# A change to a kernel

A Trainium2 kernel in raw Bass. Each change is traced through the code before it is run; then its result is given, and at the end why.

## The inputs

From the reference program:

~~~python
kernel_name = 'mk_seq_postln_d1_jaxref_r8_310f0e'
~~~

The reference program's inputs, by name, type and shape:

~~~text
L0_attn_x: float32 [16, 512, 128]
L0_attn_Wq: float32 [128, 128]
L0_attn_Wk: float32 [128, 128]
L0_attn_Wv: float32 [128, 128]
L0_attn_Wo: float32 [128, 128]
L0_attn_G1: float32 [128, 8]
L0_attn_G2: float32 [8, 128]
L0_attn_gamma: float32 [128]
L0_attn_beta: float32 [128]
L0_attn_theta: float32 [16, 1, 8]
L0_ffn_router_w: float32 [8, 128]
L0_ffn_rg: float32 [8, 128, 512]
L0_ffn_ru: float32 [8, 128, 512]
L0_ffn_rd: float32 [8, 512, 128]
L0_ffn_sg: float32 [128, 1024]
L0_ffn_su: float32 [128, 1024]
L0_ffn_sd: float32 [1024, 128]
~~~

## The kernel

This version passes the check below. Parts that the changes do not touch are left out, as marked.

~~~python
import concourse.bass as bass
from concourse import mybir
from contextlib import ExitStack
f32 = mybir.dt.float32
f32r = mybir.dt.float32r
bf16 = mybir.dt.bfloat16
i32 = mybir.dt.int32
u32 = mybir.dt.uint32
ALU = mybir.AluOpType
ACT = mybir.ActivationFunctionType
AX = mybir.AxisListType
P = 128
D = 128
B, S = 16, 512
NC = S // P
T = 64
NS = S // T - 1
H, HD = 16, 8
E, FR, FS = 8, 512, 1024
CAP = int(1.25 * B * S / E)
SLOTS = E * CAP
RW = D + 2
NT = B * S
NOWHERE = 4.0 * NT
CT = CAP // P
# ... lines 26 to 35 left out
def build(nc, x, wqk, wvg, g1t, g2, wo, gamma, beta, theta, rwt, rg, ru, rd, sg, su, sd, out):
# ... lines 37 to 39 left out
    with ctx:
        def sb(name, shape, dt=f32):
            return ctx.enter_context(nc.sbuf_tensor(name, shape, dt))
        def sem(name):
            return ctx.enter_context(nc.semaphore(name))
        xg_d = nc.dram_tensor("dispatched_rows", [SLOTS, RW], f32, kind="Internal").ap()
# ... lines 46 to 49 left out
        causal = sb("causal", [P, T])
        before = sb("before", [P, P], bf16)
        ones = sb("ones", [P, P], bf16)
        headmask = sb("headmask", [P, 2, 64])
        bits = sb("bits", [P, 8])
# ... lines 55 to 58 left out
        gam = sb("gam", [P, D])
        bet = sb("bet", [P, D])
        empty = sb("empty", [P, CT * RW])
        zeros = sb("zeros", [P, D])
        theta_s = sb("theta_s", [P, 2])
        phase = sb("phase", [P, 2])
        table = sb("table", [P, 2, S])
        rwt_s = sb("rwt_s", [P, E])
        wo_s = sb("wo_s", [P, D])
# ... lines 68 to 76 left out
        xhi = xgT_hi[:, 1, 0:2 * S].rearrange("p (i n) -> p i n", i=2)
        xlo = xgT_lo[:, 1, 0:2 * S].rearrange("p (i n) -> p i n", i=2)
        sq = sb("sq", [P, 2, S])
        QT = sb("QT", [P, 2, 2, 2, 2 * P])
        KT = sb("KT", [P, 2, 2, S])
        QM = sb("QM", [P, 2, 2, 2, 8, P])
        Kt = sb("Kt", [P, 2, NC, 256])
        VP = sb("VP", [P, 2, NC, 512])
        EM = sb("EM", [P, 2, 2, 8, T])
        SM = sb("SM", [P, NS, 128])
        oT = sb("oT", [P, 2, S])
        th = sb("th", [P, 2, S])
        y2 = sb("y2", [P, NC, D])
        pos_n = y2[:].rearrange("p c d -> p (c d)")
        wv = sb("wv", [P, NC, D])
        s1 = sb("s1", [P, NC, D])
        before_f, g1t_s, g2_s = wv[:, 0], s1[0:8, 0], s1[0:8, 1]
        x1 = sb("x1", [P, 2, NC, RW])
        x1T = sb("x1T", [P, S])
# ... lines 96 to 122 left out
        sf = sb("sf", [P, 2, S])
        xs = empty[:, 0:2 * S].rearrange("p (i c d) -> p i c d", i=2, c=NC)
        def flat(t):
            axes = "abcde"[:len(t.shape) - 1]
            return t[:].rearrange(f"p {' '.join(axes)} -> p ({' '.join(axes)})")
        xg = flat(QM)[:, 0:2 * CT * RW].rearrange("p (e j d) -> p e j d", e=2, j=CT)
        ye = flat(VP)[:, 0:2 * CT * D].rearrange("p (e j d) -> p e j d", e=2, j=CT)
        wraw = flat(QT).rearrange("p (e g n) -> p e g n", e=2, g=2)
        wd = flat(KT)[:, 0:2 * FR].rearrange("p (e f d) -> p e f d", e=2, f=FR // P)
        he = sb("he", [P, 2, FR // P, S])
        sraw = [flat(he)[:, 0:FS], flat(he)[:, FS:2 * FS]]
        hs = flat(he).rearrange("p (f n) -> p f n", n=S)
        ge = flat(QM)[:, 0:24 * P].rearrange("p (m k c d) -> p m k c d", m=3, k=2, c=NC)
        xc = flat(QM)[:, 24 * P:36 * P].rearrange("p (m c d) -> p m c d", m=3, c=NC)
        xo = flat(QM)[:, 36 * P:48 * P].rearrange("p (m c d) -> p m c d", m=3, c=NC)
        x1t = flat(QM)[:, 48 * P:52 * P].rearrange("p (c d) -> p c d", c=NC)
        y3 = [y2] + [flat(QM)[:, P * i:P * (i + 4)].rearrange("p (c d) -> p c d", c=NC) for i in (56, 60)]
        x1a = flat(QM)[:, 52 * P:56 * P].rearrange("p (c d) -> p c d", c=NC)
        expert = sb("expert", [P, 1])
        second = sb("second", [P, CT])
        goal = sb("goal", [P, CT])
        goal_i = sb("goal_i", [P, 2, CT], i32)
        w3 = [wv[:], s1[:], th[:, 0].rearrange("p (c d) -> p c d", c=NC)]
        mv3 = sb("mv3", [P, 3, NC, 2])
        minus_mean = sb("minus_mean", [P, 3, NC])
        rs3 = sb("rs3", [P, 3, NC])
        shift = sb("shift", [P, 3, NC])
        wts3 = sb("wts3", [P, 3, 2 * NC])
        EB2 = ctx.enter_context(nc.psum_tensor("energy_banks", [P, 2, 512], f32))
# ... lines 152 to 158 stand in the diff
        pe_vg = sem("vg_projected")
        pe_kt = sem("k_by_token")
        pe_E = sem("energies")
        pe_S = sem("state_summed")
        pe_av0 = sem("first_block_out")
        pe_av = sem("attention_out")
        pe_wo = sem("wo_projected")
        pe_x1T = sem("x1_transposed")
        pe_lg = sem("logits")
        pe_gt = sem("shared_gate")
        pe_up = sem("shared_up")
        pe_dn = sem("shared_down")
        a_x1h = sem("x1hi_ready"); v_x1l = sem("x1lo_ready"); a_sf = sem("shared_silu"); v_h = sem("shared_hidden"); v_xs = sem("shared_added")
        pe_pos = sem("positions")
        a_xhi = sem("xhi_ready"); a_silu = sem("silu_ready"); a_v = sem("v_ready"); a_th = sem("gate_ready")
        a_kt = sem("kt_ready"); a_out = sem("out_copied"); a_x1T = sem("x1T_ready"); a_tw = sem("route_tanh")
        v_xlo = sem("xlo_ready"); v_qk = sem("qk_turned"); v_mask = sem("energies_masked"); v_S = sem("state_masked")
        v_y = sem("gated"); v_bn = sem("stats"); v_ag = sem("moments"); v_ve = sem("variance_eps"); v_ln = sem("ln_steps")
        v_x1 = sem("x1_ready"); v_lg = sem("logits_copied"); v_rt = sem("route_steps"); v_M = sem("choices_ready")
        v_gap = sem("gap_ready"); v_slot = sem("slots_ready"); v_pos = sem("positions_read"); v_wts = sem("weights_ready")
        v_e0 = sem("first_expert_noted"); v_tok = sem("tokens_noted")
        v_M2 = sem("mean_square_steps"); v_P = sem("slot_steps")
        g_xb = sem("x_beta"); g_r1 = sem("rstd1"); g_r2 = sem("rstd2")
        g_sc = sem("rows_dispatched")
        g_qm = (sem("q_by_head_first"), sem("q_by_head_second"))
        sp_x1 = sem("sums_stored"); sp_rt = sem("route_stored"); xs_free = sem("sums_kept"); rt_free = sem("route_kept")
        e_ld = sem("expert_weights_loaded"); e_ldx = sem("expert_rows_loaded"); e_xT = sem("e_transposed"); e_gt = sem("e_gate"); e_gu = sem("e_up"); e_dn = sem("e_down")
        e_hi = sem("e_xhi"); e_lo = sem("e_xlo"); e_silu = sem("e_silu"); e_h = sem("e_hidden"); e_y = sem("e_copied")
        e_w = sem("e_weights_split"); s_ld = sem("shared_loaded"); s_w = sem("shared_split")
        y_fill = sem("expert_rows_cleared"); e_ix = sem("e_goal_steps"); e_goal = sem("e_goals")
        e_sc = (sem("e_scattered_even"), sem("e_scattered_odd"))
        m_ld = [sem(f"m_loaded{i}") for i in range(3)]; m_st = [sem(f"m_stored{i}") for i in range(3)]
        m_x1 = sem("m_x1_loaded"); m_x1a = sem("m_x1_to_add_loaded"); m_x1T = sem("m_x1_transposed"); m_a = sem("m_x1T_ready")
        m_z = sem("m_sums"); m_s = sem("m_shift"); m_w1 = sem("m_weighted"); m_w = sem("m_first_sums"); sp_x1b = sem("x1_stored")
        m_bn = sem("m_stats"); m_ag = sem("m_moments"); m_ve = sem("m_variance_eps"); m_r = sem("m_rstd"); m_o = sem("m_normed")
# ... lines 194 to 210 left out
        def position_bank(b):
            if no_ffn(b):
                return GB[:, 0:8 * NC]
            return SBK[:, P:P + 8 * NC]
        def stage2(eng, step):
            for e in range(E):
                step(e, e % 2)
        def stage3(eng, group):
            for g in range(6):
                group(g)
        def sums_of(g):
            return {0: (0, 1), 5: (-1, 0)}.get(g, (-1, 0, 1))
        block = ctx.enter_context(nc.Block())
# ... lines 224 to 233 stand in the diff
            sp.dma_start(sraw[0], sg).then_inc(s_ld, 16)
            sp.dma_start(sraw[1], su).then_inc(s_ld, 16)
            sp.dma_start(sd_s[:], sd.rearrange("(f p) d -> p f d", p=P)).then_inc(s_ld, 16)
            sp.wait_ge(c_pool, 1)
            sp.sem_inc(xs_free, 2)
            sp.sem_inc(rt_free, 2)
            def load_weights(e, par):
                sp.dma_start(wraw[:, par, 0], rg[e]).then_inc(e_ld, 16)
                sp.dma_start(wraw[:, par, 1], ru[e]).then_inc(e_ld, 16)
                sp.dma_start(wd[:, par], rd[e].rearrange("(f p) d -> p f d", p=P)).then_inc(e_ld, 16)
            def load_rows(e, par):
                sp.dma_start(xg[:, par], xg_r[e]).then_inc(e_ldx, 16)
            xg_r = xg_d.rearrange("(e p j) d -> e p j d", e=E, p=P)
            fill_r = yd_d.rearrange("(b p j) d -> b p j d", b=B, p=P)
            def step(b, par):
                if within(b, 0, B - 1):
                    sp.dma_start(fill_r[b], zeros[:].unsqueeze(1).broadcast_to([P, 2 * NT // (B * P), D])).then_inc(y_fill, 16)
                if within(b, 0, 13):
                    need(sp, ld_x, 16 * (b + 2))
                    need(sp, pe_xT, b + 1)
                    need(sp, g_xb, b + 1)
                    sp.dma_start(xin[:, par], x_v[b + 2]).then_inc(ld_x, 16)
                if (FIRST_LATE + 2 <= b < B or b == B + 1):
                    need(sp, v_x1, 4 * (b - 1))
                    sp.dma_start(x1_d[b - 2].rearrange("p (c d) -> p c d", c=NC), x1[:, par, :, 0:D]).then_inc(sp_x1b, 16)
                    need(sp, sp_x1b, 16 * min(b - 2 - FIRST_LATE + 1, LATE))
                def keep_sum(q):
                    need(sp, v_xs, q + 1)
                    sp.dma_start(x1_d[b - 3], xs[:, 1 - par].rearrange("p c d -> p (c d)")).then_inc(sp_x1, 16)
                    need(sp, sp_x1, 16 * (q + 1))
                    sp.sem_inc(xs_free, 1)
                if shared_turn(b - 1) is not None:
# ... lines 266 to 272 stand in the diff
                        for h in range(8):
                            rows = slice(16 * h, 16 * h + 16)
                            sp.dma_start(QM[rows, g2, :, :, h].rearrange("p t c n -> p (t c) n"),
                                         QT[rows, 1 - par, g2].rearrange("p t (c n) -> p (t c) n", c=2)).then_inc(g_qm[g2], 16)
                if b == B:
                    sp.wait_ge(pe_av, 4 * B)
                    load_weights(0, 0)
                if b == B + 1:
                    sp.wait_ge(g_sc, P * (B + 1))
                    load_rows(0, 0)
                if within(b, 2, B + 1):
                    need(sp, v_wts, b - 1)
                    sp.dma_start(weight_d[b - 2], wts[:, par]).then_inc(sp_rt, 16)
# ... lines 286 to 311 left out
            def load_x1(dst, r, s):
                sp.dma_start(dst.rearrange("p c d -> p (c d)"), x1_d[r]).then_inc(s, 16)
# ... lines 314 to 347 left out
                    if within(n, 1, B):
                        need(sp, m_o, 4 * n + 4)
                        m = n - 2 if 1 < n < B else {1: B - 2, B: B - 1}[n]
                        sp.dma_start(out_v[m], xo[:, (j + 2) % 3]).then_inc(m_st[(j + 2) % 3], 16)
            stage3(sp, group)
            for i, n in enumerate((6, 5, 5)):
                sp.wait_ge(m_st[i], 16 * (n + 1))
        @block.gpsimd
        def _(gp):
            g = nc.gpsimd
            g.memset(ident[:], 0.0).then_inc(c_id, 1)
            gp.wait_ge(c_id, 1)
# ... lines 360 to 410 stand in the diff
                    need(gp, v_ve, 2 * b - 1)
                    g.tensor_tensor(rs[:], ve[:], minus_half[:, 0:NC], ALU.pow).then_inc(g_r1, 1)
                if within(b, 1, B):
                    need(gp, v_ve, 2 * b)
                    g.tensor_tensor(rr[:, 1 - par], vq[:], minus_half[:].rearrange("p (a c) -> p a c", a=2),
                                    ALU.pow).then_inc(g_r2, 1)
                if within(b, -1, 14):
                    need(gp, ld_x, 16 * (f + 1))
# ... lines 419 to 432 stand in the diff
                if within(b, 2, B + 1):
                    need(gp, g_sc, P * (b - 1))
                    need(gp, v_slot, b - 1)
                    need(gp, v_e0, b - 1)
                    need(gp, v_tok, b - 1)
                    for j in range(2 * NC):
                        g.indirect_dma_start(out=xg_d, out_offset=bass.IndirectOffsetOnAxis(ap=slot[:, par, j:j + 1], axis=0),
                                             in_=x1[:, par, j % NC, :], in_offset=None, bounds_check=SLOTS - 1,
                                             oob_is_err=False).then_inc(g_sc, 16)
            stage1(gp, step)
            gp.wait_ge(pe_vg, 2 * B)
            def split(k, kp):
                for i in (0, 1):
                    need(gp, e_ld, 48 * (k + 1))
                    g.tensor_copy(we_hi[:, kp, i], wraw[:, kp, i]).then_inc(e_w, 1)
                    need(gp, e_w, 4 * k + 2 * i + 1)
                    g.tensor_tensor(we_lo[:, kp, i], wraw[:, kp, i], we_hi[:, kp, i].bitcast(f32),
                                    ALU.subtract).then_inc(e_w, 1)
            split(0, 0)
            gp.wait_ge(y_fill, 16 * B)
            def step(e, par):
                if within(e, 0, E - 2):
                    split(e + 1, 1 - par)
                need(gp, e_goal, e + 1)
                for n, (t0, cnt) in enumerate(GROUPS):
                    need(gp, e_y, 3 * e + n + 1)
# ... lines 459 to 462 left out
            stage2(gp, step)
            def group(g):
                def first_sum(j):
                    m, i = 3 * g + j, j % 3
                    final = m == B - 1
                    need(gp, m_ld[i], 64 * (g + (0 if j < 0 else 1 if j < 3 else 2)) - (16 if final else 0))
                    need(gp, m_z, 4 * (m - 1))
                    x_in = xs[:, 0] if final else xc[:, i]
                    nc.gpsimd.tensor_tensor(w3[i], ge[:, i, 0], wts3[:, i, 0:NC].unsqueeze(2).broadcast_to([P, NC, D]),
                                            ALU.mult).then_inc(m_w1, 1)
                    need(gp, m_w1, m + 1)
                    if final:
                        need(gp, v_xs, B)
# ... lines 476 to 478 left out
                for j in sums_of(g):
                    m, i = 3 * g + j, j % 3
                    if within(m, 0, B - 2):
                        first_sum(j + 1)
                    need(gp, m_ve, 2 * (m + 1))
                    need(gp, m_o, 4 * (m - 1))
                    nc.gpsimd.tensor_tensor(rs3[:, i], ve[:], minus_half[:, 0:NC], ALU.pow).then_inc(m_r, 1)
                    need(gp, m_r, m + 1)
                    nc.gpsimd.tensor_tensor(shift[:, i], minus_mean[:, i], rs3[:, i], ALU.mult).then_inc(m_s, 1)
            stage3(gp, group)
        @block.scalar
        def _(act):
# ... lines 491 to 496 stand in the diff
                a.activation(sq[:, i % 2], PB[i % 2][:], ACT.Silu).then_inc(a_silu, 1)
            def copy_out(b, c, par):
                need(act, pe_av, 4 * b + c + 1)
                need(act, pe_wo, b - 1)
                a.activation(oT[:, par, P * c:P * (c + 1)], OB[:, P * c:P * (c + 1)], ACT.Copy).then_inc(a_out, 1)
            def values(f, par, i):
                need(act, pe_vg, 2 * f + i + 1)
                need(act, pe_av, 4 * (f - 1))
                for c in (0, 1):
                    src = PB[i][:, 256 * c:256 * c + D].rearrange("p (j i d) -> p j i d", j=4, i=4)
                    a.activation(vp_view(par, 2 * i + c), src, ACT.Copy).then_inc(a_v, 1)
                need(act, v_y, f - 1)
                src = PB[i][:].rearrange("p (c n) -> p c n", c=2)[:, :, D:2 * D]
                dst = th[:, par].rearrange("p (c n) -> p c n", c=NC)[:, 2 * i:2 * i + 2]
                a.activation(dst, src, ACT.Tanh, scale=0.5).then_inc(a_th, 1)
            def shared_silu(b, f, q=None):
                q = shared_turn(b) if q is None else q
                if q is not None:
                    need(act, pe_gt, 8 * q + f + 1)
                    need(act, v_h, 8 * q + f - 1)
                    a.activation(sf[:, f % 2], GB[:], ACT.Silu).then_inc(a_sf, 1)
            def step(b, par):
                f, fp = b + 1, 1 - par
                front, core = within(b, -1, 14), within(b, 0, B - 1)
                if front:
# ... lines 522 to 527 stand in the diff
                if within(b, 2, B + 1):
                    need(act, pe_x1T, b - 1)
                    a.activation(x1T[:], PB[1][:], ACT.Copy).then_inc(a_x1T, 1)
                if shared_turn(b) is not None or b == B:
                    need(act, a_x1T, b - 1)
                    a.activation(xhi[:, 1], x1T[:], ACT.Copy).then_inc(a_x1h, 1)
                if within(b, 1, B) and not out_first:
                    copy_out(b - 1, 3, 1 - par)
                if front:
                    silu(f, fp, 0)
                shared_silu(b, 0)
                if core:
                    copy_out(b, 0, par)
                shared_silu(b, 1)
# ... lines 542 to 550 stand in the diff
                shared_silu(b, 3)
                if front:
                    silu(f, fp, 2)
                    silu(f, fp, 3)
                shared_silu(b, 4)
                if front:
                    values(f, fp, 0)
                    values(f, fp, 1)
                shared_silu(b, 5)
                if front:
                    for i in (0, 1):
                        need(act, pe_kt, 2 * f + i + 1)
                        need(act, pe_S, NS * (f - 1))
                        a.activation(Kt[:, fp, 2 * i:2 * i + 2], PB[i][:].rearrange("p (c n) -> p c n", c=2),
                                     ACT.Copy).then_inc(a_kt, 1)
# ... lines 566 to 578 left out
            def vp_view(par, c):
                v = VP[:, par, c]
                return bass.AP(tensor=v.tensor, offset=v.offset, ap=[list(v.ap[0]), [128, 4], [40, 4], [1, 8]])
            stage1(act, step)
            def split_late(r, n):
                need(act, m_x1T, n)
                a.activation(x1T[:], PB[1][:], ACT.Copy).then_inc(m_a, 1)
                need(act, m_a, n)
                need(act, pe_up, 8 * r)
                a.activation(xhi[:, 1], x1T[:], ACT.Copy).then_inc(a_x1h, 1)
            def step(e, par):
                def split(k, kp, groups):
                    for i in groups:
# ... lines 592 to 595 left out
                        a.activation(xgT_hi[:, kp, P * t0:P * (t0 + n)], PB[(3 * kp + i) % 2][:, 0:P * n],
                                     ACT.Copy).then_inc(e_hi, 1)
                def group(n):
                    for f in range(4):
# ... lines 600 to 603 left out
                        a.activation(sq[:, f % 2, 0:w], EB[f % 2][:, 0:w], ACT.Silu).then_inc(e_silu, 1)
                def rows(n):
# ... lines 606 to 609 left out
                    a.activation(ye[:, par, t0:t0 + cnt], (OB, SBK)[(n + par) % 2][:, 0:P * cnt].rearrange("p (t d) -> p t d", t=cnt),
                                 ACT.Copy).then_inc(e_y, 1)
# ... lines 612 to 620 left out
                if last_one:
                    rows(0)
# ... lines 623 to 626 left out
                else:
                    rows(0)
                rows(1)
                rows(2)
# ... lines 631 to 660 left out
                    if f in (4, 5):
                        normed(-1, ((0, 1), (2, 3))[f - 4])
                if within(g, 0, 3):
                    split_late(r + 1, g + 2)
                normed(0)
            stage3(act, group)
        @block.vector
        def _(dve):
            v = nc.vector
            n_c = [0]
            dve.sem_inc(v_pos, 2)
            turns = KT[:, 0]
            def link(ins):
# ... lines 674 to 702 stand in the diff
                if i == 0 and f == 0:
                    dve.wait_ge(c_sin, 1)
                need(dve, pe_av, 4 * (f - 1))
                if i < 2:
                    need(dve, g_qm[1], P * (f - 1))
                activated, angles = sq[:, i % 2], table[:, i % 2]
                if i < 2:
                    activated, angles = (z.rearrange("p (g n) -> p g n", g=2) for z in (activated, angles))
                v.tensor_tensor(dst, activated, angles, ALU.mult).then_inc(v_qk, 1)
            def mask(b, par, c, i):
                if within(b, 0, B - 1):
                    need(dve, pe_E, 8 * b + 2 * c + i + 1)
                    need(dve, pe_av, 4 * b + c - 1)
                    v.tensor_tensor(EM[:, c % 2, i], EB2[:, i].rearrange("p (h n) -> p h n", h=8),
                                    causal[:].unsqueeze(1).broadcast_to([P, 8, T]), ALU.mult).then_inc(v_mask, 1)
# ... lines 718 to 738 left out
            def moments(src, dst, n, s_bn, s_ag):
                for c in range(NC):
                    v.bn_stats(st[:, c], src[:, c]).then_inc(s_bn, 1)
                need(dve, s_bn, 4 * n + 4)
                for c in range(NC):
                    v.bn_aggr(dst[:, c], st[:, c]).then_inc(s_ag, 1)
                need(dve, s_ag, 4 * n + 4)
            def scale_x1(b, buf):
# ... lines 747 to 749 left out
                for c in range(NC):
                    v.tensor_scalar(x1[:, buf, c, 0:D], s1[:, c], mv2[:, c, 0:1], rr[:, buf, 0, c:c + 1],
                                    ALU.subtract, ALU.mult).then_inc(v_x1, 1)
                v.tensor_scalar(x1[:, buf, :, D], x1[:, buf, :, D], 2.0 * S, None, ALU.add).then_inc(v_tok, 1)
            def step(b, par):
# ... lines 755 to 759 left out
                if within(b, 0, 14):
                    need(dve, a_xhi, f + 1)
                    need(dve, pe_vg, 2 * f)
                    v.tensor_tensor(xlo[:, 0], PB[0][:], xhi[:, 0].bitcast(f32), ALU.subtract).then_inc(v_xlo, 1)
# ... lines 764 to 767 left out
                if q is not None:
                    need(dve, a_x1h, q + 1)
                    v.tensor_tensor(xlo[:, 1], x1T[:], xhi[:, 1].bitcast(f32), ALU.subtract).then_inc(v_x1l, 1)
# ... lines 771 to 777 left out
                if back:
                    need(dve, pe_wo, b)
                    need(dve, a_th, 2 * b)
                    v.scalar_tensor_tensor(y2[:].rearrange("p c d -> p (c d)"), th[:, 1 - par], 1.0, PB[0][:], ALU.add,
# ... lines 782 to 787 left out
                if route:
                    need(dve, pe_lg, b - 1)
                    v.tensor_copy(lg[:].rearrange("p c e -> p (c e)"), PB[1][:, 0:8 * NC]).then_inc(v_lg, 1)
# ... lines 791 to 797 left out
                if route:
# ... lines 799 to 804 left out
                    v.tensor_tensor(gap[:], m8[:, :, 0], m8[:, :, 1], ALU.subtract).then_inc(v_rt, 1)
# ... lines 806 to 809 left out
                    v.tensor_tensor(oh[:], iota8[:], ixf[:].rearrange("p k c -> p (k c)").unsqueeze(2).broadcast_to([P, 2 * NC, 8]),
# ... lines 811 to 813 left out
                if back:
                    for c in range(NC):
                        v.scalar_tensor_tensor(wv[:, c], y2[:, c], mv[:, c, 0:1], gam[:], ALU.subtract,
# ... lines 817 to 842 left out
                if route:
                    need(dve, pe_pos, b - 1)
                    posb = position_bank(b).rearrange("p (c e) -> p c e", c=NC)
                    v.tensor_scalar(over[:], posb, float(CAP), FAR, ALU.is_ge, ALU.mult).then_inc(v_P, 1)
# ... lines 847 to 880 left out
            def step(e, par):
                def goals(k, kp):
# ... lines 883 to 890 left out
                    v.tensor_scalar(goal_i[:, kp], goal[:], NOWHERE, None, ALU.min).then_inc(e_goal, 1)
                goals(e, par)
                def split(k, kp, groups):
                    for i in groups:
# ... lines 895 to 898 left out
                        cols = slice(P * t0, P * (t0 + n))
                        v.tensor_tensor(xgT_lo[:, kp, cols], PB[(3 * kp + i) % 2][:, 0:P * n],
                                        xgT_hi[:, kp, cols].bitcast(f32), ALU.subtract).then_inc(e_lo, 1)
                def group(n):
                    hp = (n + par) % 2
                    for f in range(4):
# ... lines 905 to 910 left out
                        v.tensor_tensor(he[:, hp, f, 0:w], sq[:, f % 2, 0:w], EB[2 + f % 2][:, 0:w],
# ... lines 912 to 922 left out
            def group(g):
# ... lines 924 to 954 left out
                def split(n, r):
                    need(dve, a_x1h, r + 1)
                    v.tensor_tensor(xlo[:, 1], x1T[:], xhi[:, 1].bitcast(f32), ALU.subtract).then_inc(v_x1l, 1)
# ... lines 958 to 994 left out
                hidden(5)
                spread(0)
                hidden(6)
                hidden(7)
                weighted(1)
                if within(g, 0, 3):
                    split(g + 1, r + 1)
                stats(1)
                spread(1)
                if within(g, 0, 3):
                    added(r, g + 1)
            stage3(dve, group)
# ... lines 1007 to 1014 stand in the diff
                t.matmul(dst, w_hi, x_lo, start=False, stop=False)
                return t.matmul(dst, w_lo, x_hi, start=False, stop=True)
            def project(f, i):
                bank = i % 2
                if i == 0:
                    need(pe, a_xhi, f + 1)
# ... lines 1021 to 1026 stand in the diff
                else:
                    need(pe, a_silu, 4 * f + 2)
                    need(pe, v_lg, f - 2)
                cols = slice(P * i, P * (i + 1))
                three(PB[bank][:], wqk_hi[:, cols], wqk_lo[:, cols], xhi[:, 0], xlo[:, 0]).then_inc(pe_qk, 1)
            def step(b, par):
# ... lines 1033 to 1040 stand in the diff
                    if c % 2 == 0 and i == 0:
                        need(pe, g_qm[c // 2], P * (b + 1))
                    need(pe, v_mask, 8 * b + 2 * c + i - 1)
                    for s in (0, 1):
                        tok = slice(T * s, T * (s + 1))
                        ins = t.matmul(EB2[T * s:T * (s + 1), i], KT[:, par, i, P * c + T * s:P * c + T * (s + 1)],
                                       QM[:, c // 2, i, c % 2, :, tok], start=True, stop=True)
                    ins.then_inc(pe_E, 1)
                    k = 2 * c + i
                    if k == NS:
                        return
                    if k == 0:
                        need(pe, a_kt, 2 * b + 2)
# ... lines 1054 to 1057 left out
                    tok = slice(T * i, T * (i + 1))
                    for half in (0, 1):
                        ins = t.matmul(SBK[:, T * half:T * half + T], Kt[tok, par, c, P * half:P * half + P],
# ... lines 1061 to 1063 left out
                def attend(b, par, c, s):
# ... lines 1065 to 1071 left out
                    tok = slice(P * c + T * s, P * c + T * (s + 1))
                    keys = slice(T * s, T * (s + 1))
                    k = 2 * c + s
                    for half in (0, 1):
                        if k > 0:
                            t.matmul(OB[T * half:T * half + T, tok], SM[:, k - 1, T * half:T * half + T],
                                     QT[:, par, c // 2, half, P * (c % 2) + T * s:P * (c % 2) + T * (s + 1)], start=True, stop=False)
                    for i in range(4):
                        for j in range(4):
                            h = 4 * j + i
                            ins = t.matmul(OB[32 * j:32 * j + 32, tok], VP[keys, par, c, 32 * h:32 * h + 32],
                                           EM[keys, c % 2, h // 8, h % 8], start=(k == 0 and i == 0), stop=(i == 3))
                    ins.then_inc((pe_av0, pe_av)[s], 1)
                def shared_pair(f, q=None):
# ... lines 1086 to 1089 left out
                    ff = slice(P * f, P * (f + 1))
# ... lines 1091 to 1097 left out
                    three(GB[:], ws_hi[:, 0, ff], ws_lo[:, 0, ff], xhi[:, 1], xlo[:, 1]).then_inc(pe_gt, 1)
# ... lines 1099 to 1101 left out
                    three(UB[:], ws_hi[:, 1, ff], ws_lo[:, 1, ff], xhi[:, 1], xlo[:, 1]).then_inc(pe_up, 1)
# ... lines 1103 to 1119 left out
                        attend(b - 1, 1 - par, 3, s)
                def turn_x1():
                    need(pe, v_x1, 4 * (b - 1))
                    need(pe, a_kt, 2 * last(b) + 2)
                    need(pe, v_lg, b - 2)
                    for c in range(NC):
                        ins = t.transpose(PB[1][:, P * c:P * (c + 1)], x1[:, par, c, 0:D], ident[:])
                    ins.then_inc(pe_x1T, 1)
                part(0, 0)
                shared_down((0, 1))
                if front:
                    need(pe, ld_x, 16 * (f + 1))
                    need(pe, a_kt, 2 * f)
# ... lines 1133 to 1145 stand in the diff
                    turn_x1()
                part(1, 0)
                shared_pair(0)
                part(1, 1)
                shared_pair(1)
                if front:
                    project(f, 1)
                if back:
# ... lines 1154 to 1159 stand in the diff
                    ins.then_inc(pe_wo, 1)
                if route:
                    need(pe, a_x1T, b - 1)
                    need(pe, a_silu, 4 * last(b + 1) + 2)
                    for c in range(NC):
                        ins = t.matmul(PB[1][:, 8 * c:8 * c + 8], x1T[:, P * c:P * (c + 1)], rwt_s[:], start=True, stop=True)
                    ins.then_inc(pe_lg, 1)
                part(2, 0)
                shared_pair(2)
                part(2, 1)
                shared_pair(3)
                if front:
                    project(f, 2)
                    project(f, 3)
                shared_pair(4)
# ... lines 1175 to 1180 stand in the diff
                        ins.then_inc(pe_vg, 1)
                part(3, 0)
                shared_pair(5)
                if front:
                    need(pe, v_qk, 4 * f + 4)
                    for i in (0, 1):
                        need(pe, a_v, 4 * f + 2 * i + 2)
                        need(pe, a_th, 2 * f + i + 1)
                        for c in (0, 1):
                            for half in (0, 1):
                                ins = t.transpose(PB[i][:, 256 * c + P * half:256 * c + P * half + P],
                                                  KT[:, fp, half, P * (2 * i + c):P * (2 * i + c + 1)], ident[:])
                        ins.then_inc(pe_kt, 1)
                part(3, 1)
                if route:
# ... lines 1196 to 1200 left out
                    t.matmul(o.rearrange("p (c e) -> p c e", c=NC), ones[:], seen[:].unsqueeze(1).broadcast_to([P, NC, 8]),
# ... lines 1202 to 1206 left out
                    t.matmul(o, before[:], mf, start=False, stop=True).then_inc(pe_pos, 1)
# ... lines 1208 to 1217 left out
            def three_r(dst, tok):
                t.matmul(dst, xhi[:, 0, tok], wvg_hi, start=True, stop=False)
                t.matmul(dst, xhi[:, 0, tok], wvg_lo, start=False, stop=False)
                return t.matmul(dst, xlo[:, 0, tok], wvg_hi, start=False, stop=True)
            def v_rows(par, c, half, tok):
                v = VP[tok, par, c]
                return bass.AP(tensor=v.tensor, offset=v.offset + 256 * half, ap=[list(v.ap[0]), [128, 2], [40, 4], [1, 8]])
            stage1(pe, step)
            def turn_late(n):
                need(pe, m_x1, 16 * n)
                for c in range(NC):
                    ins = t.transpose(PB[1][:, P * c:P * (c + 1)], x1t[:, c], ident[:])
                ins.then_inc(m_x1T, 1)
            def step(e, par):
                def turn_rows(k, kp, groups):
                    need(pe, e_ldx, 16 * (k + 1))
                    for i in groups:
# ... lines 1235 to 1237 left out
                        for c in range(n):
                            ins = t.transpose(PB[bank][:, P * c:P * (c + 1)], xg[:, kp, t0 + c, 0:D], ident[:])
                        ins.then_inc(e_xT, 1)
                def gate_up(n):
                    cols = slice(P * GROUPS[n][0], P * (GROUPS[n][0] + GROUPS[n][1]))
# ... lines 1243 to 1246 left out
                    for f in range(4):
                        need(pe, e_h, 12 * e + 4 * n + f - 1)
                        ff = slice(P * f, P * (f + 1))
# ... lines 1250 to 1277 left out
            def group(g):
# ... lines 1279 to 1283 left out
                for f in range(8):
                    n = 8 * r + f
                    ff = slice(P * f, P * (f + 1))
                    need(pe, a_sf, n - 1)
                    three((GB[:], EB2[:, 0])[f % 2], ws_hi[:, 0, ff], ws_lo[:, 0, ff], xhi[:, 1], xlo[:, 1]).then_inc(pe_gt, 1)
# ... lines 1289 to 1291 left out
                    three((UB[:], EB2[:, 1])[f % 2], ws_hi[:, 1, ff], ws_lo[:, 1, ff], xhi[:, 1], xlo[:, 1]).then_inc(pe_up, 1)
# ... lines 1293 to 1303 left out
def kernel(**inputs):
# ... lines 1305 to 1310 left out
    def doubled(w):
        w = w.reshape(D, 2, H // 2, 1, HD)
        return _np.broadcast_to(w, (D, 2, H // 2, 2, HD)).reshape(D, 2 * P)
    theta = _np.broadcast_to(d["theta"].reshape(2, H // 2, 1, HD), (2, H // 2, 2, HD)).reshape(2, P).T
    arrays = {
        "x": x, "wqk": _np.concatenate([doubled(d["Wq"]), doubled(d["Wk"])], axis=1), "wv": d["Wv"],
        "g1t": d["G1"].T, "g2": d["G2"], "wo": d["Wo"], "gamma": d["gamma"], "beta": d["beta"], "theta": theta,
        "rwt": d["router_w"].T, "rg": d["rg"], "ru": d["ru"], "rd": d["rd"], "sg": d["sg"], "su": d["su"], "sd": d["sd"],
# ... lines 1319 to 1322 left out
    args.append(nc.dram_tensor("out_x", (B, S, D), _mybir.dt.float32, kind="ExternalOutput").ap())
# ... lines 1324 to 1326 left out
~~~

## The check

Each version is built for the chip and then run in the instruction-level simulator with its race detector on. The run must end, and the outputs must be finite and agree with the reference within bounds. A version can fail by a data race, a semaphore race, a deadlock, NaN or inf, wrong values, a read of memory that it has not written, or a refusal by the build. The simulator fills memory that was never written with NaN and refuses most reads of bytes that still belong to an earlier tile.

## Change 1, to the kernel above

~~~diff
--- before.py
+++ after.py
@@ -152,7 +152,7 @@
         banks = [ctx.enter_context(nc.psum_tensor(f"bank{i}", [P, 512], f32)) for i in range(6)]
         PB, OB, SBK, GB, UB = banks[0:2], banks[2], banks[3], banks[4], banks[5]
         EB = [EB2[:, 0], EB2[:, 1], GB, UB]
-        ld_w = sem("weights_loaded"); ld_x = sem("x_loaded"); c_pool = sem("pool_constants"); c_id = sem("identity")
+        ld_w = sem("weights_loaded"); ld_q = sem("wqk_loaded"); ld_g = sem("wv_g1_g2_loaded"); ld_t = sem("theta_loaded"); z_vp = sem("values_cleared"); z_qm = sem("q_by_head_cleared"); ld_x = sem("x_loaded"); c_pool = sem("pool_constants"); c_id = sem("identity")
         c_dve = sem("dve_constants"); c_sin = sem("table_ready"); c_g = sem("g1g2_product"); c_warm = sem("act_table_warm")
         pe_xT = sem("x_transposed")
         pe_qk = sem("qk_projected")
@@ -224,10 +224,12 @@
         @block.sync
         def _(sp):
             sp.dma_start(xin[:, 0], x_v[0]).then_inc(ld_x, 16)
-            for dst, src in [(sq[:, 0], wqk), (sq[:, 1, 0:D], wvg), (g1t_s, g1t), (g2_s, g2), (wo_s[:], wo),
-                             (theta_s[:], theta), (rwt_s[:], rwt),
-                             (gam[:], gamma.rearrange("(o d) -> o d", o=1).broadcast_to([P, D])),
-                             (bet[:], beta.rearrange("(o d) -> o d", o=1).broadcast_to([P, D]))]:
+            sp.dma_start(sq[:, 0], wqk).then_inc(ld_q, 16)
+            sp.dma_start(theta_s[:], theta).then_inc(ld_t, 16)
+            for dst, src in [(g1t_s, g1t), (g2_s, g2), (sq[:, 1, 0:D], wvg)]:
+                sp.dma_start(dst, src).then_inc(ld_g, 16)
+            for dst, src in [(bet[:], beta.rearrange("(o d) -> o d", o=1).broadcast_to([P, D])), (wo_s[:], wo), (rwt_s[:], rwt),
+                             (gam[:], gamma.rearrange("(o d) -> o d", o=1).broadcast_to([P, D]))]:
                 sp.dma_start(dst, src).then_inc(ld_w, 16)
             sp.wait_ge(ld_x, 16)
             sp.dma_start(xin[:, 1], x_v[1]).then_inc(ld_x, 16)
@@ -266,7 +268,7 @@
                     keep_sum(shared_turn(b - 1))
                 if within(b, -1, 14):
                     if b == -1:
-                        sp.wait_ge(c_pool, 22)
+                        sp.wait_ge(z_qm, 2)
                     need(sp, v_qk, 4 * b + 6)
                     for g2 in (0, 1):
                         need(sp, pe_E, 8 * b + 4 * g2 + 4)
@@ -360,51 +362,50 @@
             g.affine_select(out=ident[:], in_=ident[:], compare_op=ALU.not_equal, fill=1.0, base=0,
                             pattern=[[-1, P]], channel_multiplier=1).then_inc(c_id, 1)
             g.memset(zeros[:], 0.0).then_inc(c_pool, 1)
+            g.iota(pos_n, [[1, S]], base=0, channel_multiplier=0,
+                   allow_small_or_imprecise_dtypes=True).then_inc(c_pool, 1)
+            g.memset(bits[:], 1.0).then_inc(c_pool, 1)
+            gp.wait_ge(c_pool, 3)
+            g.affine_select(out=bits[:], in_=bits[:], compare_op=ALU.is_ge, fill=0.0, base=0,
+                            pattern=[[-16, 8]], channel_multiplier=1).then_inc(c_pool, 1)
+            gp.wait_ge(c_pool, 4)
+            g.affine_select(out=bits[:], in_=bits[:], compare_op=ALU.is_ge, fill=0.0, base=7,
+                            pattern=[[16, 8]], channel_multiplier=-1).then_inc(c_pool, 1)
             g.memset(causal[:], 1.0).then_inc(c_pool, 1)
             g.memset(before_f, 1.0).then_inc(c_pool, 1)
             g.memset(ones[:], 1.0).then_inc(c_pool, 1)
             g.memset(headmask[:], 1.0).then_inc(c_pool, 1)
-            g.memset(bits[:], 1.0).then_inc(c_pool, 1)
             g.memset(minus_half[:], -0.5).then_inc(c_pool, 1)
             g.memset(seen[:], 0.0).then_inc(c_pool, 1)
             g.iota(iota8[:], [[0, 2 * NC], [1, 8]], base=0, channel_multiplier=0,
                    allow_small_or_imprecise_dtypes=True).then_inc(c_pool, 1)
             g.iota(eoff[:], [[0, NC], [CAP, 8]], base=0, channel_multiplier=0,
                    allow_small_or_imprecise_dtypes=True).then_inc(c_pool, 1)
-            g.iota(pos_n, [[1, S]], base=0, channel_multiplier=0,
-                   allow_small_or_imprecise_dtypes=True).then_inc(c_pool, 1)
-            gp.wait_ge(c_pool, 11)
-            for n, rows in ((11, slice(0, T)), (12, slice(T, P))):
+            for n, rows in ((13, slice(0, T)), (14, slice(T, P))):
                 gp.wait_ge(c_pool, n)
                 g.affine_select(out=causal[rows], in_=causal[rows], compare_op=ALU.is_ge, fill=0.0, base=0,
                                 pattern=[[1, T]], channel_multiplier=-1).then_inc(c_pool, 1)
-            gp.wait_ge(c_pool, 13)
+            gp.wait_ge(c_pool, 15)
             g.affine_select(out=before_f, in_=before_f, compare_op=ALU.is_gt, fill=0.0, base=0,
                             pattern=[[1, P]], channel_multiplier=-1).then_inc(c_pool, 1)
             hm = headmask[:].rearrange("p t (h j) -> p t h j", h=8)
             g.affine_select(out=hm, in_=hm, compare_op=ALU.is_ge, fill=0.0, base=0,
                             pattern=[[0, 2], [-16, 8], [0, 8]], channel_multiplier=1).then_inc(c_pool, 1)
-            g.affine_select(out=bits[:], in_=bits[:], compare_op=ALU.is_ge, fill=0.0, base=0,
-                            pattern=[[-16, 8]], channel_multiplier=1).then_inc(c_pool, 1)
-            gp.wait_ge(c_pool, 16)
+            gp.wait_ge(c_pool, 17)
             g.affine_select(out=hm, in_=hm, compare_op=ALU.is_ge, fill=0.0, base=15,
                             pattern=[[0, 2], [16, 8], [0, 8]], channel_multiplier=-1).then_inc(c_pool, 1)
-            g.affine_select(out=bits[:], in_=bits[:], compare_op=ALU.is_ge, fill=0.0, base=7,
-                            pattern=[[16, 8]], channel_multiplier=-1).then_inc(c_pool, 1)
-            g.memset(VP[:, 0], 0.0).then_inc(c_pool, 1)
-            g.memset(VP[:, 1], 0.0).then_inc(c_pool, 1)
-            g.memset(QM[:, 0], 0.0).then_inc(c_pool, 1)
-            g.memset(QM[:, 1], 0.0).then_inc(c_pool, 1)
-            g.memset(empty[:], 0.0).then_inc(c_pool, 1)
-            gp.wait_ge(c_pool, 23)
-            g.memset(empty[:].rearrange("p (j w) -> p j w", w=RW)[:, :, D:D + 1], NOWHERE).then_inc(c_pool, 1)
             g.iota(x1[:, 0, :, D], [[1, NC]], base=-2 * S, channel_multiplier=NC,
                    allow_small_or_imprecise_dtypes=True).then_inc(c_pool, 1)
             g.iota(x1[:, 1, :, D], [[1, NC]], base=-S, channel_multiplier=NC,
                    allow_small_or_imprecise_dtypes=True).then_inc(c_pool, 1)
             g.memset(expert[:], 0.0).then_inc(c_pool, 1)
+            gp.wait_ge(c_sin, 1)
+            g.memset(VP[:, 1], 0.0).then_inc(c_pool, 1)
+            g.memset(empty[:], 0.0).then_inc(c_pool, 1)
+            gp.wait_ge(c_pool, 23)
+            g.memset(empty[:].rearrange("p (j w) -> p j w", w=RW)[:, :, D:D + 1], NOWHERE).then_inc(c_pool, 1)
             xg_r = xg_d.rearrange("(e p j) d -> e p (j d)", e=E, p=P)
-            gp.wait_ge(ld_w, 9 * 16)
+            gp.wait_ge(ld_w, 4 * 16)
             def step(b, par):
                 f = b + 1
                 if within(b, 1, B):
@@ -419,14 +420,14 @@
                     need(gp, v_ln, 8 * (f - 1))
                     g.tensor_tensor(xb[:, 1 - par], xin[:, 1 - par], bet[:].unsqueeze(1).broadcast_to([P, NC, D]),
                                     ALU.add).then_inc(g_xb, 1)
-                if b == 0:
+                if b == 1:
                     gp.wait_ge(s_ld, 48)
                     for i in (0, 1):
                         g.tensor_copy(ws_hi[:, i], sraw[i]).then_inc(s_w, 1)
                         gp.wait_ge(s_w, 2 * i + 1)
                         g.tensor_tensor(ws_lo[:, i], sraw[i], ws_hi[:, i].bitcast(f32), ALU.subtract).then_inc(s_w, 1)
                 if b in (0, 1):
-                    gp.wait_ge(c_pool, 27)
+                    gp.wait_ge(c_pool, 24)
                     gp.wait_ge(g_qm[1], P * (b + 1))
                     for e in range(b * E // 2, (b + 1) * E // 2):
                         gp.dma_start(xg_r[e], empty[:]).then_inc(g_sc, 16)
@@ -491,6 +492,9 @@
             a = nc.scalar
             act.wait_ge(c_pool, 1)
             a.activation(warm[:], zeros[:, 0:1], ACT.Silu).then_inc(c_warm, 1)
+            def clear(t, count):
+                return a.activation(t.rearrange("p (a n) -> p a n", n=P), zeros[:].unsqueeze(1).broadcast_to([P, count // P, P]), ACT.Copy)
+            clear(VP[:, 0].rearrange("p c n -> p (c n)"), 4 * 512).then_inc(z_vp, 1)
             def silu(f, par, i):
                 need(act, pe_qk, 4 * f + i + 1)
                 need(act, v_qk, 4 * f + i - 1)
@@ -522,6 +526,8 @@
                     need(act, pe_xT, f + 1)
                     need(act, pe_vg, 2 * f)
                     a.activation(xhi[:, 0], PB[0][:], ACT.Copy).then_inc(a_xhi, 1)
+                if b == -1:
+                    clear(flat(QM)[:, 0:32 * P], 32 * P).then_inc(z_qm, 1)
                 out_first = b == B
                 if out_first:
                     copy_out(b - 1, 3, 1 - par)
@@ -542,9 +548,12 @@
                 if front:
                     silu(f, fp, 1)
                 if b == -1:
-                    act.wait_ge(c_dve, 19)
+                    clear(flat(QM)[:, 32 * P:64 * P], 32 * P).then_inc(z_qm, 1)
+                    act.wait_ge(c_dve, 18)
                     a.activation(table[:], table[:], ACT.Sin).then_inc(c_sin, 1)
-                    act.wait_ge(c_pool, 20)
+                    act.wait_ge(z_vp, 1)
+                if b == 0:
+                    act.wait_ge(c_pool, 22)
                 shared_silu(b, 2)
                 if core:
                     copy_out(b, 1, par)
@@ -674,29 +683,32 @@
                 n_c[0] += 1
                 ins.then_inc(c_dve, 1)
                 dve.wait_ge(c_dve, n_c[0])
-            dve.wait_ge(c_pool, 18)
+            dve.wait_ge(c_pool, 5)
             link(v.tensor_reduce(cosine[:], bits[:], AX.X, ALU.add))
-            link(v.tensor_copy(before[:], before_f))
             link(v.tensor_scalar(phase[:, 0:1], cosine[:], 0.25, None, ALU.mult))
             link(v.tensor_scalar(phase[:, 1:2], cosine[:], 1.5707963267948966, None, ALU.mult))
-            dve.wait_ge(ld_w, 9 * 16)
+            dve.wait_ge(ld_q, 16)
             link(v.tensor_copy(wqk_hi, sq[:, 0]))
             link(v.tensor_tensor(wqk_lo, sq[:, 0], wqk_hi.bitcast(f32), ALU.subtract))
+            dve.wait_ge(a_xhi, 1)
+            v.tensor_tensor(xlo[:, 0], PB[0][:], xhi[:, 0].bitcast(f32), ALU.subtract).then_inc(v_xlo, 1)
+            dve.wait_ge(ld_g, 3 * 16)
             dve.wait_ge(c_g, 1)
-            link(v.tensor_copy(sq[:, 1, D:2 * D], PB[0][:, 0:D]))
+            link(v.tensor_copy(sq[:, 1, D:2 * D], PB[1][:, 0:D]))
             link(v.tensor_copy(wvg_hi, sq[:, 1, 0:2 * D]))
             link(v.tensor_tensor(wvg_lo, sq[:, 1, 0:2 * D], wvg_hi.bitcast(f32), ALU.subtract))
+            dve.wait_ge(ld_t, 16)
             link(v.tensor_scalar(table[:, 0], pos_n, theta_s[:, 0:1], None, ALU.mult))
             link(v.tensor_scalar(table[:, 1], pos_n, theta_s[:, 1:2], None, ALU.mult))
             link(v.tensor_scalar(turns, table[:], 0.15915494309189535, phase[:, 0:1], ALU.mult, ALU.add))
-            dve.wait_ge(a_xhi, 1)
-            v.tensor_tensor(xlo[:, 0], PB[0][:], xhi[:, 0].bitcast(f32), ALU.subtract).then_inc(v_xlo, 1)
             link(v.tensor_scalar(turns, turns, MAGIC, None, ALU.add))
             link(v.tensor_scalar(turns, turns, MAGIC, None, ALU.subtract))
             for part in TWO_PI:
                 link(v.scalar_tensor_tensor(table[:], turns, -part, table[:], ALU.mult, ALU.add))
             link(v.tensor_scalar(table[:], table[:], phase[:, 1:2], PI_IN, ALU.add, ALU.min))
             link(v.tensor_scalar(table[:], table[:], -PI_IN, None, ALU.max))
+            dve.wait_ge(c_pool, 21)
+            link(v.tensor_copy(before[:], before_f))
             def turn(f, fp, i):
                 dst = QT[:, fp, :, i] if i < 2 else KT[:, fp, i % 2]
                 need(dve, a_silu, 4 * f + i + 1)
@@ -1007,8 +1019,6 @@
         @block.tensor
         def _(pe):
             t = nc.tensor
-            pe.wait_ge(ld_w, 9 * 16)
-            t.matmul(PB[0][:, 0:D], g1t_s, g2_s, start=True, stop=True).then_inc(c_g, 1)
             pe.wait_ge(c_id, 2)
             def three(dst, w_hi, w_lo, x_hi, x_lo):
                 t.matmul(dst, w_hi, x_hi, start=True, stop=False)
@@ -1021,6 +1031,8 @@
                     need(pe, v_xlo, f + 1)
                 elif i == 1:
                     need(pe, a_x1T, f - 2)
+                    if f == 0:
+                        pe.wait_ge(c_dve, 6)
                 elif i == 2:
                     need(pe, a_silu, 4 * f + 1)
                     need(pe, v_y, f - 1)
@@ -1033,8 +1045,6 @@
                 f, fp = b + 1, 1 - par
                 front, core = within(b, -1, 14), within(b, 0, B - 1)
                 back, route = within(b, 1, B), within(b, 2, B + 1)
-                if b == -1:
-                    pe.wait_ge(c_dve, 7)
                 def energies(c, i):
                     if c == 0 and i == 0:
                         need(pe, v_qk, 4 * b + 4)
@@ -1133,13 +1143,16 @@
                     for c in range(NC):
                         ins = t.transpose(PB[0][:, P * c:P * (c + 1)], xin[:, fp, c], ident[:])
                     ins.then_inc(pe_xT, 1)
+                if b == -1:
+                    pe.wait_ge(ld_g, 3 * 16)
+                    t.matmul(PB[1][:, 0:D], g1t_s, g2_s, start=True, stop=True).then_inc(c_g, 1)
                 x1_late = no_ffn(b) or b == B
                 if route and not x1_late:
                     turn_x1()
                 part(0, 1)
                 shared_down((2, 3))
                 if b == -1:
-                    pe.wait_ge(c_dve, 9)
+                    pe.wait_ge(c_dve, 5)
                 if front:
                     project(f, 0)
                 if x1_late:
@@ -1154,6 +1167,8 @@
                     need(pe, a_out, 4 * b)
                     need(pe, a_silu, 4 * last(b + 1) + 1)
                     need(pe, v_y, b - 1)
+                    if b == 1:
+                        pe.wait_ge(ld_w, 4 * 16)
                     for c in range(NC):
                         ins = t.matmul(PB[0][:, P * c:P * (c + 1)], oT[:, 1 - par, P * c:P * (c + 1)], wo_s[:],
                                        start=True, stop=True)
@@ -1175,6 +1190,8 @@
                 if front:
                     for i in (0, 1):
                         need(pe, a_silu, 4 * f + 3 + i)
+                        if f == 0:
+                            pe.wait_ge(c_dve, 8)
                         for c in (0, 1):
                             tok = slice(P * (2 * i + c), P * (2 * i + c + 1))
                             ins = three_r(PB[i][:, 256 * c:256 * c + 256], tok)
~~~

### Trace

**Step 1. Inventory, in diff order.**
- PSUM/semaphores: adds `ld_q`, `ld_g`, `ld_t`, `z_vp`, `z_qm`.
- SP loads: nine loads on `ld_w` become 1 on `ld_q` (`sq[:, 0]`), 1 on `ld_t`, 3 on `ld_g` (`g1t_s`, `g2_s`, `sq[:, 1, 0:D]`) and 4 on `ld_w`.
- SP q copies: `c_pool` 22 becomes `z_qm` 2.
- GpSimd: constants reordered; clears of `VP[:, 0]` and `QM` removed; waits renumbered; `c_sin` wait added.
- GpSimd steps: the shared weight split moves from b = 0 to b = 1; the `empty` wait becomes 24.
- ACT: new `clear` of `VP[:, 0]` and of `QM` in halves; `c_dve` 19 becomes 18; `c_pool` 22 at b = 0.
- DVE: setup chain reordered; the g1·g2 product is read from `PB[1]`.
- PE: the product moves into `PB[1]` after the first transposes; `c_dve` waits become 5, 6 and 8; `ld_w` wait at b = 1.

**Step 2. `c_pool` numbering.** zeros 1, pos_n 2, bits 3, bits selects 4 and 5, causal 6, before_f 7, ones 8, headmask 9, minus_half 10, seen 11, iota8 12, eoff 13. Causal selects 14 and 15, before_f 16, hm 17, hm 18, x1 iotas 19 and 20, expert 21, `VP[:, 1]` 22, empty 23, NOWHERE 24. Each wait (3, 4, 13, 14, 15, 17, 23) matches its operand. DVE's 5 covers bits and `pos_n`; its 21 covers `before_f`, causal and headmask; ACT's 22 covers `VP[:, 1]`. The numbering closes.

**Step 3. `c_dve` numbering.** cosine 1, phase 2 and 3, wqk_hi 4, wqk_lo 5, product copy 6, wvg_hi 7, wvg_lo 8, tables 9 and 10, turns 11, magic 12 and 13. The old wait of 19 implies three `TWO_PI` parts (16 links besides them), so these are 14 to 16. The last two are 17 and 18, and before is 19. `act.wait_ge(c_dve, 18)` is the finished table before Sin. Consistent.

**Step 4. Is there a startup cycle?** PE transposes x into `PB[0]`, then waits `ld_g` 48 and issues the product (`c_g`). ACT copies `xhi` after `pe_xT`. DVE reaches link 5, waits `a_xhi`, makes `xlo`, then waits `c_g`. PE waits `c_dve` 5 only after issuing `c_g`. GpSimd waits `c_sin` only after `c_pool` 21, which is the last value DVE asks for. `c_sin` needs `c_dve` 18, which needs `c_pool` 5. SP's `z_qm` 2 comes from ACT's second clear, which precedes the Sin. No cycle in these lines.

**Step 5. The clears.** `QM` holds 2·2·2·8·128 = 8192 elements per partition, which is 64·P; the two halves of 32·P cover it. `VP[:, 0]` is 4·512 = 2048 elements. The source `zeros` is ordered by `act.wait_ge(c_pool, 1)`. `QM` is first filled by the SP copies after `z_qm` 2. `VP[:, 0]` values are written by ACT after its own `z_vp` wait. An SBUF-to-SBUF activation copy is a legal form. Nothing open here.

**Step 6. PSUM banks at startup.** The product now goes to `PB[1][:, 0:D]`, and `PB[1]` is next written by `project(0, 1)`. Its added `pe.wait_ge(c_dve, 6)` follows the DVE copy of `PB[1]`. `PB[0]` is read by ACT (`a_xhi`) and DVE (`v_xlo`); `project(0, 0)` waits for both. The banks are guarded.

**Step 7. Who last reads the staging in `sq`, and who overwrites it?** `sq` is `[P, 2, S]`. Raw wqk sits in `sq[:, 0]`; raw wv sits in `sq[:, 1, 0:D]` and the product in `sq[:, 1, D:2 * D]`. DVE reads them thus:
- links 4 and 5 read `sq[:, 0]`;
- link 6 writes `sq[:, 1, D:2 * D]`;
- links 7 and 8 read `sq[:, 1, 0:2 * D]`.

ACT overwrites both halves through `a.activation(sq[:, i % 2], PB[i % 2][:], ACT.Silu)`. For i = 0 it needs `pe_qk` 1. `project(0, 0)` comes after `c_dve` 5, so links 4 and 5 are finished. That half closes.

**Step 8. The same question for i = 1.** `silu(0, ·, 1)` has `need(act, pe_qk, 2)` and `need(act, v_qk, 0)`; the latter asks for nothing. It writes all 512 columns of `sq[:, 1]`, including columns 0 to 255. `pe_qk` 2 comes from `project(0, 1)`, whose waits at f = 0 are `a_x1T` −2 (empty) and `c_dve` 6. Value 6 is only the product copy. Links 7 and 8, the two readers of `sq[:, 1, 0:2 * D]`, raise 7 and 8 afterwards.

Does something earlier cover 8? Before the change PE waited `c_dve` 9, the old wvg_lo, ahead of `project(f, 0)`; that wait is now 5. The new wait for 8 stands before `three_r`, after projects 0 to 3. ACT's own wait of 18 comes after `silu(f, fp, 1)` and after the second `clear`. At b = −1 `shared_silu(b, 0)` and `copy_out(b, 0, par)` are not core work and carry no wait on DVE. The other DVE event on the path, `v_xlo` 1, precedes link 6.

So the ACT write of `sq[:, 1]` is unordered with DVE's reads at links 7 and 8. The Trainium skill's overview says that engines run in parallel and synchronize only through semaphores, and that unsynced concurrent access to the same memory is a hazard. Three 512-column matmuls after `c_dve` 6 may usually let the two DVE operations finish, but no semaphore says so.

**Step 9. Remaining places.** `gam` is read by DVE in `back` steps after `need(dve, pe_wo, b)`; PE waited `ld_w` 64 before the first `pe_wo`, so that is ordered, as is `rwt_s`. `bet` is read by GpSimd after its own 64. `theta_s` follows `ld_t`. `before_f` lies in `wv`, rewritten by DVE after link 19. `g1t_s` and `g2_s` lie in `s1`, rewritten by DVE after its `c_g` wait. The later shared split is guarded by `s_ld` 48; the lines on which PE awaits `s_w` are left out.

**Step 10. Weighing.** The counts, banks, clears and moved loads hold. One hazard remains: at f = 0, ACT's Silu into `sq[:, 1]` is reached through `c_dve` 6, while DVE's links 7 and 8 still read the first 256 columns of that half. The missing order exists on every schedule, even where timing happens to give right numbers, so the race detector is expected to report a data race on `sq` in the startup phase, before any output is compared.

Verdict before the run: it fails with a data race (chance of passing: 7 in 100).

### Result

The version failed with a data race.

~~~text
RaceCondition: Single-core race (core 0)
WRITE(sq) without proper synchronization with prior op READ(sq) which is DVE instruction #9, but this WRITE is only synchronized with DVE instructions through #7.
Prior Instruction I-3628 : DVE TensorTensor wait:S[dve_constants]>=7 out=[dt.float32r@we_lo_set+1536:[[2048, 128], [1, 256]]] in=[dt.float32@sq_set+512:[[1024, 128], [1, 256]], dt.float32@we_hi_set+1536:[[2048, 128], [1, 256]]] op=AluOpType.subtract  update:S[dve_constants]++1
Current Instruction I-1907 : ACT Activation wait:S[qk_projected]>=2 out=[dt.float32@sq_set+512:[[1024, 128], [1, 512]]] in=[dt.float32@bank1_set:[[512, 128], [1, 512]], 0, 1, 0] func=ActivationFunctionType.Silu  update:S[silu_ready]++1
~~~

## Trying a fix

Step 8 found this. DVE instruction #9 is link 8, the `wvg_lo` subtract; with the `xlo` subtract as #6, "through #7" is link 6, the `c_dve` 6 behind `pe_qk` 2. ACT's `silu(f, fp, 1)` must itself wait for `c_dve` 8; PE's 6 suffices for `PB[1]`.

~~~diff
--- before.py
+++ after.py
@@ -547,4 +547,6 @@
                 shared_silu(b, 1)
                 if front:
+                    if f == 0:
+                        act.wait_ge(c_dve, 8)
                     silu(f, fp, 1)
                 if b == -1:
~~~

Count 8 is raised by the last reader of the raw wv and product in `sq[:, 1]`, and every link waits for its own count, so the Silu write is ordered after both reads. DVE reaches 8 using `a_xhi`, `ld_g` and `c_g`, all supplied before this ACT wait, so no cycle arises. The first write of `sq[:, 0]` already follows `c_dve` 5. The remaining risk is a second startup race in left-out lines. Chance of passing: 88 in 100.

The patched version passed the check.

The pass confirms that the reported race is gone and that the startup order still completes in the check; the patched version was not run on a chip. The patch cures the fault: ACT's second Silu waits for both readers. The wait also holds back what follows on ACT, such as the second `clear` of `QM`, until link 8 has finished. The wait need not stand on ACT, as the sentence before the patch has it: raising PE's `pe.wait_ge(c_dve, 6)` to 8 would also order the write after both reads, through `pe_qk` 2, but would hold back `project(0, 1)` too.

## Why change 1 failed

The deciding rule is in the overview of the Trainium skill: engines run in parallel and synchronize only through semaphores. In the passing kernel `pe.wait_ge(c_dve, 9)`, then the count of `wvg_lo`, stood before `project(f, 0)` and so protected every `silu`. On a chip the same order is missing from the failing version, and a late DVE read would take Silu output as weights; that was not run.

The trace in hindsight. Step 8 decided the case. The `c_pool` and `c_dve` counts of steps 2 and 3 recount to the same numbers. Step 9 left the PE wait on `s_w` open as unprinted. The patched version's pass supports the closed steps on counts, banks and startup order in the simulator; it settles nothing about a chip. No second fault was reported.

To carry over. When a broad startup wait is split into smaller counts, list every buffer that the old count protected, including staging reused by a third engine, and check that each overwrite is still ordered after the last read, by its own wait or through another engine's.
